# A change to a kernel

A Trainium2 kernel in raw Bass. Each change is traced through the code before it is run; then its result is given, and at the end why.

## The inputs

From the reference program:

~~~python
kernel_name = 'mk_conv_seq_d2_conv_nchw512_r2_3fd8e4'
~~~

The reference program's inputs, by name, type and shape:

~~~text
x: float32 [2, 256, 48, 48]
L0_conv_Wq: float32 [256, 256]
L0_conv_bq: float32 [256]
L0_conv_Wk: float32 [256, 256]
L0_conv_bk: float32 [256]
L0_conv_Wv: float32 [256, 256]
L0_conv_bv: float32 [256]
L0_conv_Wo: float32 [256, 256]
L0_conv_bo: float32 [256]
L0_conv_W1: float32 [1024, 256]
L0_conv_b1: float32 [1024]
L0_conv_g1: float32 [1024]
L0_conv_be1: float32 [1024]
L0_conv_W2: float32 [256, 1024]
L0_conv_b2: float32 [256]
L0_conv_g2: float32 [256]
L0_conv_be2: float32 [256]
L1_conv_g: float32 [1, 256, 1, 1]
L1_conv_w_qkv: float32 [768, 256]
L1_conv_w_out: float32 [256, 256]
L1_conv_b_out: float32 [256]
~~~

## The kernel

This version passes the check below. Parts that the changes do not touch are left out, as marked.

~~~python
from contextlib import ExitStack
import numpy as np
import concourse.bass as bass
from concourse import mybir
F32 = mybir.dt.float32
F32R = mybir.dt.float32r
I32 = mybir.dt.int32
ALU = mybir.AluOpType
ACT = mybir.ActivationFunctionType
AX = mybir.AxisListType
P = 128
B, C, N = 2, 256, 48 * 48
KC = C // P
HEADS, D = 8, 32
# ... lines 15 to 19 left out
BANK = 512
PAIR = 2 * P
PAIRS = N // PAIR
MCH = N // P
PRE = 6
PCOLS = N // PRE
PM = PCOLS // P
# ... lines 27 to 37 left out
NTG = len(TGROUPS)
def cols(start, n):
    return slice(start, start + n) if isinstance(start, int) else bass.ds(start, n)
class Tally:
    semaphore = None
def wait_alone(engine, semaphore, value):
    engine.wait_ge(semaphore, value)
    engine.sem_inc(Tally.semaphore, 1)
def constants(nc, ctx):
    sb = lambda name, shape, dt=F32: ctx.enter_context(nc.sbuf_tensor(name, shape, dt))
    k = {
        "ident": sb("ident", [P, P]),
        "ones": sb("ones", [P, P]),
        "ones_r": sb("ones_r", [P, P], F32R),
        "add_up": sb("add_up", [P, D]),
# ... lines 53 to 56 left out
    Tally.semaphore = ctx.enter_context(nc.semaphore("waits_alone"))
    with nc.Block() as block:
# ... lines 59 to 66 left out
        def _(dve):
            dve.memset(k["ones"][:, :], 1.0)
            dve.memset(k["ones_r"][:, :].bitcast(F32), 1.0)
            for quadrant in range(4):
                rows = slice(D * quadrant, D * quadrant + D)
# ... lines 72 to 74 left out
            for quadrant in range(4):
                rows = slice(D * quadrant, D * quadrant + D)
                dve.tensor_copy(k["add_up"][rows, :], k["ident"][rows, rows])
    return k
def over_steps(engine, step):
    with engine.Fori(0, HEADS) as h:
        for b in range(B):
            head = h * B + b
            with engine.Fori(0, PRE // 2) as half:
                for r in range(2):
                    step(head * PAIRS + half * 2 + r, half * 2 + r, (b + r) % 2, h, b, head)
            for i in range(PRE, PAIRS):
                step(head * PAIRS + i, i, (b + i) % 2, h, b, head)
class BankUses:
    def __init__(self, plain, preparing, before):
        self.plain, self.preparing, self.before = plain, preparing, before
        self.head = PRE * preparing + (PAIRS - PRE) * plain
    def __call__(self, head, i):
        if isinstance(i, int) and i >= PRE:
            return head * self.head + self.before + PRE * self.preparing + (i - PRE) * self.plain
        return head * self.head + self.before + i * self.preparing
def load_projections(sync, w_s, drams, h, loaded):
    for t, w in zip(w_s, drams):
# ... lines 98 to 107 stand in the diff
        self.k_raw, self.k_part = sb("k_raw", [P, PCOLS]), sb("k_part", [P, PCOLS], F32R)
        self.q_raw, self.q_part = sb("q_raw", [P, PAIR]), sb("q_part", [P, PAIR], F32R)
        self.k_stack = [sb(f"k_stack{n}", [P, N], F32R) for n in range(2)]
        self.q_stack = [sb(f"q_stack{n}", [P, PAIR], F32R) for n in range(2)]
        self.v_cols = sb("v_cols", [D, PCOLS])
        self.o_head = [sb(f"o_head{n}", [D, N]) for n in range(2)]
        self.bank = ctx.enter_context(nc.psum_tensor(name + "bank", [P, BANK], F32))
        self.x_loaded, self.bias_loaded = sem("x_loaded"), sem("bias_loaded")
        self.wq_loaded, self.wkv_loaded = sem("wq_loaded"), sem("wkv_loaded")
        self.buffers_set = sem("buffers_set")
        self.bank_filled, self.bank_kept = sem("bank_filled"), sem("bank_kept")
        self.k_stack_ready, self.q_stack_ready = sem("k_stack_ready"), sem("q_stack_ready")
        self.o_ready, self.o_stored = sem("o_ready"), sem("o_stored")
        self.pool_order = sem("pool_order")
# ... lines 122 to 124 left out
        if biases:
            sync.wait_ge(self.buffers_set, 1)
            for t, src in zip((self.bq_s, self.bk_s, self.bv_s), biases):
                for r in range(t.shape[0] // D):
                    sync.dma_start(t[D * r:D * r + D, 0:HEADS],
                                   src).then_inc(self.bias_loaded, 16)
    def load_and_store(self, sync, w_q, w_k, w_v, ao, wait_written):
        sync.sem_inc(self.o_stored, 32)
        def store(h, b):
            wait_written(h * B + b)
            sync.dma_start(ao.rearrange("(h d) n -> h d n", d=D)[h, :, b * N:b * N + N],
                           self.o_head[b][:, :]).then_inc(self.o_stored, 16)
        def per_head(h, h_next):
# ... lines 138 to 144 stand in the diff
            per_head(h, h + 1)
        per_head(HEADS - 1, HEADS - 1)
        sync.wait_ge(self.o_stored, 32 + 16 * HEAD_STEPS)
    def bank_free(self, pe, use):
        if not (isinstance(use, int) and use == 0):
            wait_alone(pe, self.bank_kept, use)
    def project(self, pe, use, out, weights, b, col, n):
        self.bank_free(pe, use)
        for kc in range(KC):
            last = pe.matmul(out, weights[:, kc, :], self.xs[:, kc, b, cols(col, n)],
                             start=kc == 0, stop=kc == KC - 1)
        last.then_inc(self.bank_filled, 1)
    def project_q(self, pe, use, b, i):
        self.project(pe, use, self.bank[:, 0:PAIR], self.wq_s, b, i * PAIR, PAIR)
    def project_k(self, pe, use, b, c):
        self.project(pe, use, self.bank[:, 0:PCOLS], self.wk_s, b, c * PCOLS, PCOLS)
    def project_v(self, pe, use, b, c):
        self.project(pe, use, self.bank[0:D, 0:PCOLS], self.wv_s, b, c * PCOLS, PCOLS)
    def turn_v(self, pe, use):
        self.bank_free(pe, use)
        for m in range(PM):
            last = pe.transpose(self.bank[:, D * m:D * m + D], self.v_cols[:, P * m:P * m + P],
                                self.cst["ident"][0:D, 0:D])
        last.then_inc(self.bank_filled, 1)
    def keep(self, act, use, out, rows, n, bias):
        wait_alone(act, self.bank_filled, use + 1)
        act.activation(out, self.bank[0:rows, 0:n], ACT.Identity, bias=bias).then_inc(self.bank_kept, 1)
    def keep_q(self, act, use, h, pairs_before):
        if not (isinstance(pairs_before, int) and pairs_before == 0):
            act.wait_ge(self.q_stack_ready, pairs_before)
        self.keep(act, use, self.q_raw[:, :], P, PAIR, self.bq_s[:, cols(h, 1)])
    def keep_k(self, act, use, h, chunks_before):
        if not (isinstance(chunks_before, int) and chunks_before == 0):
            act.wait_ge(self.k_stack_ready, chunks_before)
        self.keep(act, use, self.k_raw[:, :], P, PCOLS, self.bk_s[:, cols(h, 1)])
    def keep_v(self, act, use, h):
        self.keep(act, use, self.v_cols[:, :], D, PCOLS, self.bv_s[:, cols(h, 1)])
    def split(self, pool, raw, low, part, out, order, done):
        pool.tensor_scalar(part, raw, 0.0, low[:, 0:1], ALU.add, ALU.mult).then_inc(self.pool_order, 1)
        pool.wait_ge(self.pool_order, order)
        pool.tensor_tensor(out, raw, part.bitcast(F32), ALU.subtract).then_inc(done, 1)
    def split_k(self, pool, use, b, c, order):
        wait_alone(pool, self.bank_kept, use + 1)
        self.split(pool, self.k_raw[:, :], self.cst["k_low"], self.k_part[:, :],
                   self.k_stack[b][:, cols(c * PCOLS, PCOLS)], order, self.k_stack_ready)
    def split_q(self, pool, use, parity, order):
        wait_alone(pool, self.bank_kept, use + 1)
        self.split(pool, self.q_raw[:, :], self.cst["q_low"], self.q_part[:, :],
                   self.q_stack[parity][:, :], order, self.q_stack_ready)
def attention_top(nc, cst, xs, x, w_q, w_k, w_v, b_q, b_k, b_v, ao):
    ctx = ExitStack()
    with ctx:
# ... lines 197 to 203 stand in the diff
        probs_t = [sb(f"probs_t{n}", [P, MCH, P]) for n in range(2)]
        scratch = sb("scratch", [P, N])
        top8 = sb("top8", [P, 2, CHUNKS + 1, 8])
        cand = sb("cand", [P, 2, CAND])
        best = sb("best", [P, 2, TOPK])
        missed = sb("missed", [P, 2])
        flag, flag_t, flags = sb("flag", [P, D]), sb("flag_t", [P, D]), sb("flags", [1, P])
# ... lines 211 to 214 left out
        sums, one_by_sum = sb("sums", [P, 2]), sb("one_by_sum", [P, 2])
        diagonal = [sb(f"diagonal{n}", [P, P]) for n in range(2)]
        parts = sb("parts", [P, PAIR])
        ps_s = ctx.enter_context(nc.psum_tensor("a_ps_s", [P, 5 * BANK], F32))
        ps_t = [ctx.enter_context(nc.psum_tensor(f"a_ps_t{n}", [P, BANK], F32)) for n in range(2)]
        scores_done, scores_kept = sem("scores_done"), sem("scores_kept")
        kth_ready = sem("kth_ready")
        penalty_ready, masked_ready, probs_ready = sem("penalty_ready"), sem("masked_ready"), sem("probs_ready")
        turned, turned_kept = sem("turned"), sem("turned_kept")
        diagonal_ready = sem("diagonal_ready")
        v_projected, v_cols_kept, v_turned, v_kept = (sem("v_projected"), sem("v_cols_kept"), sem("v_turned"),
                                                      sem("v_kept"))
        tops_taken, dve_order = sem("tops_taken"), sem("dve_order")
        block = ctx.enter_context(nc.Block())
        @block.sync
        def _(sync):
            for b in range(B):
                for kc in range(KC):
                    sync.dma_start(xs[:, kc, b, :], x[b, kc * P:kc * P + P, :]).then_inc(sh.x_loaded, 16)
            sh.load_first(sync, w_q, w_k, w_v, (b_q, b_k, b_v))
            sh.load_and_store(sync, w_q, w_k, w_v, ao,
                              lambda head: sync.wait_ge(sh.bank_kept, uses(head, PAIRS)))
        @block.tensor
        def _(pe):
            def score(tile, u, parity, b, first=False):
                if not first:
                    pe.wait_ge(scores_kept, tile)
                for c, n in SCOLS:
                    last = pe.matmul(ps_s[:, c:c + n], sh.q_stack[parity][:, P * u:P * u + P],
                                     sh.k_stack[b][:, c:c + n], start=True, stop=True)
                last.then_inc(scores_done, 1)
            def turn(u, g):
                m0, n = TGROUPS[g]
                bank = ps_t[(NTG * u + g) % 2]
# ... lines 249 to 251 left out
                last.then_inc(turned, 1)
            def weigh(tile, u, g, b):
                pe.wait_ge(turned_kept, tile * NTG + g + 1)
                m0, n = TGROUPS[g]
                for m in range(m0, m0 + n):
                    rows = slice(D * (m % 4), D * (m % 4) + D)
                    last = pe.matmul(sh.bank[rows, P * u:P * u + P], v_s[b][:, m, :], probs_t[u][:, m, :],
                                     start=m < 4, stop=m + 4 >= MCH)
                return last
            pe.wait_ge(sh.x_loaded, 16 * B * KC)
            def project_v(b, c):
                for kc in range(KC):
                    last = pe.matmul(ps_t[0][0:D, 0:PCOLS], sh.wv_s[:, kc, :], xs[:, kc, b, cols(c * PCOLS, PCOLS)],
                                     start=kc == 0, stop=kc == KC - 1)
                last.then_inc(v_projected, 1)
            def turn_v(n):
                wait_alone(pe, v_cols_kept, n + 1)
                for m in range(PM):
                    last = pe.transpose(ps_t[1][:, D * m:D * m + D], sh.v_cols[:, P * m:P * m + P],
                                        cst["ident"][0:D, 0:D])
                last.then_inc(v_turned, 1)
# ... lines 273 to 281 left out
            pe.wait_ge(sh.k_stack_ready, PRE)
            for n in range(2):
                pe.wait_ge(sh.q_stack_ready, n + 1)
                for u in range(2):
                    score(2 * n + u, u, n, 0, first=n + u == 0)
            pe.wait_ge(sh.q_stack_ready, 3)
            score(4, 0, 0, 0)
            def step(pair, i, parity, h, b, head):
                use = uses(head, i)
                tail = isinstance(i, int)
# ... lines 292 to 311 left out
                for g in range(NTG):
# ... lines 313 to 315 left out
                    if g == 3:
                        if tail and i + 3 == PAIRS:
                            pe.wait_ge(sh.k_stack_ready, (head + 2) * PRE)
                        pe.wait_ge(sh.q_stack_ready, pair + 4)
# ... lines 320 to 327 left out
                last.then_inc(sh.bank_filled, 1)
                sh.bank_free(pe, use + 1)
                pe.matmul(sh.bank[0:D, 0:PAIR], cst["add_up"][:, :], parts[:, :], start=True,
                          stop=True).then_inc(sh.bank_filled, 1)
            over_steps(pe, step)
        @block.scalar
        def _(act):
            def keep_v_cols(h, n):
                wait_alone(act, v_projected, n + 1)
                act.activation(sh.v_cols[:, :], ps_t[0][0:D, 0:PCOLS], ACT.Identity,
                               bias=sh.bv_s[:, cols(h, 1)]).then_inc(v_cols_kept, 1)
            def keep_v(b, c, n):
                wait_alone(act, v_turned, n + 1)
                act.activation(v_s[b][:, cols(c * PM, PM), :],
                               ps_t[1][:, 0:PM * D].rearrange("p (m d) -> p m d", d=D),
                               ACT.Copy).then_inc(v_kept, 1)
            def keep_scores(tile, n):
                act.wait_ge(scores_done, tile + 1)
                act.activation(scores[n][:, :], ps_s[:, 0:N], ACT.Copy).then_inc(scores_kept, 1)
# ... lines 347 to 355 left out
            def exponentials(tile, u, parity):
                act.wait_ge(masked_ready, tile + 1)
                act.activation(probs[u][:, :], probs[u][:, :], ACT.Exp, scale=SCALE,
                               bias=minus_max[parity][:, u:u + 1], accum_out=sums[:, u:u + 1]
                               ).then_inc(probs_ready, 1)
            def keep_turned(tile, u, g):
                m0, n = TGROUPS[g]
                act.wait_ge(turned, tile * NTG + g + 1)
                act.activation(probs_t[u][:, m0:m0 + n, :],
                               ps_t[(NTG * u + g) % 2][:, 0:n * P].rearrange("p (m q) -> p m q", q=P),
                               ACT.Copy).then_inc(turned_kept, 1)
# ... lines 367 to 372 left out
            def step(pair, i, parity, h, b, head):
                use = uses(head, i)
                tail = isinstance(i, int)
# ... lines 376 to 397 left out
                act.wait_ge(sh.bank_filled, use + 1)
                act.activation(parts[:, :], sh.bank[:, 0:PAIR], ACT.Copy).then_inc(sh.bank_kept, 1)
                penalty(1, 1 - parity)
                wait_alone(act, sh.o_stored, 16 * (head + 1))
                wait_alone(act, sh.bank_filled, use + 2)
                act.activation(sh.o_head[b][:, cols(i * PAIR, PAIR)], sh.bank[0:D, 0:PAIR],
                               ACT.Copy).then_inc(sh.bank_kept, 1)
            over_steps(act, step)
        @block.gpsimd
        def _(pool):
# ... lines 408 to 413 left out
            def step(pair, i, parity, h, b, head):
                use = uses(head, i)
                tail = isinstance(i, int)
                splits = PRE + 3 + head * (PAIRS + PRE) + (PRE + i if tail else i * 2)
# ... lines 418 to 427 left out
        def _(dve):
# ... lines 429 to 443 left out
            def diagonals(u):
                dve.tensor_scalar(diagonal[u][:, :], cst["ident"][:, :], one_by_sum[:, u:u + 1], None,
                                  ALU.mult).then_inc(diagonal_ready, 1)
# ... lines 447 to 549 left out
def mlp(nc, cst, xs, ao, x1, w_o, b_o, w_1, b_1, g_1, be_1, w_2, b_2, g_2, be_2, g_rms):
    CW = BANK
    NCH = B * N // CW
    ctx = ExitStack()
    with ctx:
        sb = lambda name, shape, dt=F32: ctx.enter_context(nc.sbuf_tensor("m_" + name, shape, dt))
        sem = lambda name: ctx.enter_context(nc.semaphore("m_" + name))
# ... lines 557 to 570 left out
        first_ao_loaded, ao_loaded = sem("first_ao_loaded"), sem("ao_loaded")
        w1_loaded, w2_loaded, vec_loaded = sem("w1_loaded"), sem("w2_loaded"), sem("vec_loaded")
        proj_done, o_ready = sem("proj_done"), sem("o_ready")
        hid_done, hid_kept = sem("hid_done"), sem("hid_kept")
        var1_ready, dev1_ready, bn1_ready, bn_order = (sem("var1_ready"), sem("dev1_ready"), sem("bn1_ready"),
                                                       sem("bn_order"))
        relu_done, y_done, y_kept = sem("relu_done"), sem("y_done"), sem("y_kept")
        var2_ready, dev2_ready, bn2_ready = sem("var2_ready"), sem("dev2_ready"), sem("bn2_ready")
        y_scaled, x1_ready, x1_stored = sem("y_scaled"), sem("x1_ready"), sem("x1_stored")
        squares_ready, sums_done, norm_ready = sem("squares_ready"), sem("sums_done"), sem("norm_ready")
        xn_order, xn_ready = sem("xn_order"), sem("xn_ready")
# ... lines 582 to 605 left out
        def _(pe):
            def project(c):
                pe.wait_ge(o_ready, c)
# ... lines 609 to 613 left out
            def hidden(c):
                pe.wait_ge(o_ready, c + 1)
# ... lines 616 to 651 left out
        def _(act):
            act.sem_inc(hid_kept, 4)
            act.sem_inc(y_kept, KC)
            act.sem_inc(norm_ready, 1)
            act.wait_ge(vec_loaded, 16 * 8)
            with act.Fori(0, NCH) as c:
                for mt in range(MT):
                    act.wait_ge(hid_done, c * MT + mt + 1)
                    act.activation(hid[:, c, mt, :], ps_h[mt % 4][:, :], ACT.Identity,
                                   bias=vec["b_1"][:, mt:mt + 1]).then_inc(hid_kept, 1)
# ... lines 662 to 668 left out
            def keep_y(c):
                for oc in range(KC):
                    act.wait_ge(y_done, c * KC + KC)
                    act.activation(hid[:, c, oc, :], ps_o[:, oc, :], ACT.Identity,
                                   bias=vec["b_2"][:, oc:oc + 1]).then_inc(y_kept, 1)
# ... lines 674 to 693 left out
        def _(dve):
            def residual(c):
# ... lines 696 to 700 left out
                last.then_inc(o_ready, 1)
# ... lines 702 to 706 left out
            def batchnorm(blocks, stats, mean, gamma, beta, scale, shift, var_ready, dev_ready, ready, order):
# ... lines 708 to 710 left out
                dve.wait_ge(bn_order, order + 1)
                dve.tensor_scalar(mean[:, :, 1], mean[:, :, 1], BN_EPS, None, ALU.add).then_inc(var_ready, 1)
                dve.wait_ge(dev_ready, 1)
                dve.reciprocal(scale[:, :], mean[:, :, 1]).then_inc(bn_order, 1)
                dve.wait_ge(bn_order, order + 2)
                dve.tensor_tensor(scale[:, :], scale[:, :], gamma[:, :], ALU.mult).then_inc(bn_order, 1)
                dve.wait_ge(bn_order, order + 3)
                dve.tensor_tensor(shift[:, :], mean[:, :, 0], scale[:, :], ALU.mult).then_inc(bn_order, 1)
                dve.wait_ge(bn_order, order + 4)
                dve.tensor_tensor(shift[:, :], beta[:, :], shift[:, :], ALU.subtract).then_inc(ready, 1)
# ... lines 721 to 729 left out
            with dve.Fori(0, NCH) as c:
                for oc in range(KC):
                    dve.wait_ge(y_kept, c * KC + oc + 1 + KC)
                    dve.bn_stats(stats2[:, oc, cols(c * 6, 6)], hid[:, c, oc, :]).then_inc(xn_order, 1)
# ... lines 734 to 736 left out
            with dve.Fori(0, NCH) as c:
                dve.wait_ge(y_scaled, c + 1)
                dve.tensor_tensor(hid[:, c, 0:KC, :], hid[:, c, 0:KC, :], xf[:, :, cols(c * CW, CW)],
                                  ALU.add).then_inc(x1_ready, 1)
            base = NCH * KC
            with dve.Fori(0, NCH) as c:
# ... lines 743 to 746 left out
                dve.reciprocal(norm, norm).then_inc(xn_order, 1)
                dve.wait_ge(xn_order, base + c * 2 + 2)
                for kc in range(KC):
                    dve.scalar_tensor_tensor(xf[:, kc, cols(c * CW, CW)], hid[:, c, kc, :],
                                             vec["g_rms"][:, kc:kc + 1], norm, ALU.mult, ALU.mult)
            xn = xf[:, :, :]
            dve.drain()
            dve.tensor_scalar(xn, xn, float(C) ** 0.5, None, ALU.mult).then_inc(xn_ready, 1)
            dve.wait_ge(xn_ready, 1)
def attention_full(nc, cst, xs, w_q, w_k, w_v, ao):
    ctx = ExitStack()
    with ctx:
# ... lines 759 to 787 stand in the diff
                if not first:
                    pe.wait_ge(max_ready, tile)
                for c, n in SCOLS:
                    last = pe.matmul(ps_s[:, c:c + n], sh.q_stack[parity][:, P * u:P * u + P],
                                     sh.k_stack[b][:, c:c + n], start=True, stop=True)
                last.then_inc(scores_done, 1)
            def shifted(pair, g, parity, b):
                bank = ps_t[(parity + g) % 2]
                if g == 0:
                    pe.wait_ge(diagonal_ready, pair + 1)
                pe.wait_ge(expo_ready, pair * GROUPS + g + 1)
                for m in range(PER):
                    block_of_k = sh.k_stack[b][:, P * (PER * g + m):P * (PER * g + m) + P]
# ... lines 801 to 813 stand in the diff
                sh.project_v(pe, 3 * c + 1, 0, c)
                sh.turn_v(pe, 3 * c + 2)
            pe.wait_ge(sh.wq_loaded, 64)
            for n in range(2):
                sh.project_q(pe, 3 * PRE + n, 0, n)
            pe.wait_ge(sh.k_stack_ready, PRE)
# ... lines 820 to 874 stand in the diff
                               ACT.Exp, scale=SCALE).then_inc(expo_ready, 1)
            act.wait_ge(sh.buffers_set, 1)
# ... lines 877 to 961 stand in the diff
            def diagonals(pair, parity):
                dve.wait_ge(max_ready, 2 * pair + 2)
                for u in range(2):
                    last = dve.tensor_scalar(minus_max[parity][:, P * u:P * u + P], cst["ident"][:, :],
# ... lines 966 to 993 stand in the diff
    CHB = N // CW
    ctx = ExitStack()
    with ctx:
        sb = lambda name, shape, dt=F32: ctx.enter_context(nc.sbuf_tensor("o_" + name, shape, dt))
        sem = lambda name: ctx.enter_context(nc.semaphore("o_" + name))
        w, bias = sb("w", [P, KC, C]), sb("bias", [P, KC])
        a, y = sb("a", [P, KC, B * N]), sb("y", [P, KC, B * N])
        ps = ctx.enter_context(nc.psum_tensor("o_ps", [P, KC, BANK], F32))
        w_loaded, a_loaded = sem("w_loaded"), [sem(f"a_loaded{b}") for b in range(B)]
        proj_done, added, stored = sem("proj_done"), sem("added"), sem("stored")
        block = ctx.enter_context(nc.Block())
        @block.sync
        def _(sync):
            sync.dma_start(w[:, :, :], w_out.rearrange("(k p) o -> p k o", p=P)).then_inc(w_loaded, 16)
            sync.dma_start(bias[:, :], b_out).then_inc(w_loaded, 16)
            for b in range(B):
                for kc in range(KC):
                    for t, src in ((a, ao), (y, x1)):
                        sync.dma_start(t[:, kc, b * N:b * N + N],
# ... lines 1013 to 1029 stand in the diff
                                             a[:, kc, cols(c * CW + b * N, CW)], start=kc == 0, stop=kc == KC - 1)
                    last.then_inc(proj_done, 1)
        @block.vector
        def _(dve):
            dve.wait_ge(w_loaded, 32)
            for b in range(B):
                dve.wait_ge(a_loaded[b], 64)
                with dve.Fori(0, CHB) as c:
                    dve.wait_ge(proj_done, c + b * CHB + 1)
                    for oc in range(KC):
                        y_c = y[:, oc, cols(c * CW + b * N, CW)]
                        last = dve.scalar_tensor_tensor(y_c, ps[:, oc, 0:CW], bias[:, oc:oc + 1], y_c,
                                                        ALU.add, ALU.add)
                    last.then_inc(added, 1)
def build(nc, t, out, stop=None):
    ao0 = nc.dram_tensor("ao0", [C, B * N], F32).ap()
    x1 = nc.dram_tensor("x1", [C, B * N], F32).ap()
    ao1 = nc.dram_tensor("ao1", [C, B * N], F32).ap()
    ctx = ExitStack()
    with ctx:
        xs = ctx.enter_context(nc.sbuf_tensor("xs", [P, KC, B, N], F32))
        cst = constants(nc, ctx)
# ... lines 1052 to 1058 left out
def per_partition(v, rows=P):
# ... lines 1060 to 1087 left out
~~~

## The check

Each version is built for the chip and then run in the instruction-level simulator with its race detector on. The run must end, and the outputs must be finite and agree with the reference within bounds. A version can fail by a data race, a semaphore race, a deadlock, NaN or inf, wrong values, a read of memory that it has not written, or a refusal by the build. The simulator fills memory that was never written with NaN and refuses most reads of bytes that still belong to an earlier tile.

## Change 1, to the kernel above

~~~diff
--- before.py
+++ after.py
@@ -98,10 +98,10 @@
         for r in range(t.shape[2] // D):
             sync.dma_start(t[:, :, D * r:D * r + D], w[h]).then_inc(loaded, 16)
 class Shared:
-    def __init__(self, nc, ctx, cst, xs, name, ahead, uses):
+    def __init__(self, nc, ctx, cst, xs, name, ahead, uses, q_use):
         sb = lambda n, shape, dt=F32: ctx.enter_context(nc.sbuf_tensor(name + n, shape, dt))
         sem = lambda n: ctx.enter_context(nc.semaphore(name + n))
-        self.cst, self.xs, self.uses = cst, xs, uses
+        self.cst, self.xs, self.uses, self.q_use = cst, xs, uses, q_use
         self.ahead = ahead
         self.wq_s, self.wk_s, self.wv_s = sb("wq", [P, KC, 4 * D]), sb("wk", [P, KC, 4 * D]), sb("wv", [P, KC, D])
         self.bq_s, self.bk_s, self.bv_s = sb("bq", [P, HEADS + 1]), sb("bk", [P, HEADS + 1]), sb("bv", [D, HEADS + 1])
@@ -138,7 +138,7 @@
             sync.wait_ge(self.bank_filled, self.uses(h * B, PRE))
             load_projections(sync, (self.wk_s, self.wv_s), (w_k, w_v), h_next, self.wkv_loaded)
             store(h, 0)
-            sync.wait_ge(self.bank_filled, self.uses(h * B + 1, PAIRS - self.ahead - 1) + 1)
+            sync.wait_ge(self.bank_filled, self.uses(h * B + 1, PAIRS - self.ahead - 1) + self.q_use + 1)
             load_projections(sync, (self.wq_s,), (w_q,), h_next, self.wq_loaded)
             store(h, 1)
         with sync.Fori(0, HEADS - 1) as h:
@@ -197,7 +197,7 @@
         sb = lambda name, shape, dt=F32: ctx.enter_context(nc.sbuf_tensor("a_" + name, shape, dt))
         sem = lambda name: ctx.enter_context(nc.semaphore("a_" + name))
         uses = BankUses(plain=3, preparing=4, before=PRE + 3)
-        sh = Shared(nc, ctx, cst, xs, "a_", 3, uses)
+        sh = Shared(nc, ctx, cst, xs, "a_", 3, uses, 0)
         v_s = [sb(f"v{n}", [P, MCH, D]) for n in range(2)]
         scores = [sb(f"scores{n}", [P, N]) for n in range(4)]
         probs = [sb(f"probs{n}", [P, N]) for n in range(2)]
@@ -759,29 +759,30 @@
         sb = lambda name, shape, dt=F32: ctx.enter_context(nc.sbuf_tensor("b_" + name, shape, dt))
         sem = lambda name: ctx.enter_context(nc.semaphore("b_" + name))
         GROUPS, PER = MCH // 2, 2
-        uses = BankUses(plain=2, preparing=5, before=3 * PRE + 2)
-        sh = Shared(nc, ctx, cst, xs, "b_", 2, uses)
-        v_raw = sb("v_raw", [P, PM, D])
-        v_stack = [sb(f"v_stack{n}", [P, MCH, 3 * D], F32R) for n in range(2)]
+        ADDED_BY_POOL = 5
+        uses = BankUses(plain=3, preparing=6, before=3 * PRE + 3)
+        sh = Shared(nc, ctx, cst, xs, "b_", 3, uses, 2)
+        v_s = [sb(f"v{n}", [P, MCH, D]) for n in range(2)]
         expo = [sb(f"expo{n}", [P, MCH, PAIR]) for n in range(2)]
-        high, low = sb("high", [P, MCH, PAIR], F32R), sb("low", [P, MCH, PAIR], F32R)
+        pool_sum = [sb(f"pool_sum{n}", [P, PER, PAIR]) for n in range(2)]
+        dve_sum = [sb(f"dve_sum{n}", [P, PER, PAIR]) for n in range(2)]
         row_max = sb("row_max", [P, 2])
         minus_max = [sb(f"minus_max{n}", [P, PAIR], F32R) for n in range(2)]
-        av_high, av_low, av_sum = sb("av_high", [D, PAIR]), sb("av_low", [D, PAIR]), sb("av_sum", [D, PAIR])
-        rden = sb("rden", [D, PAIR])
+        parts = sb("parts", [P, 2, PAIR])
+        whole = sb("whole", [D, 2, PAIR])
+        one_by_sum = sb("one_by_sum", [D, PAIR])
         ps_s = ctx.enter_context(nc.psum_tensor("b_ps_s", [P, 5 * BANK], F32))
         ps_t = [ctx.enter_context(nc.psum_tensor(f"b_ps_t{n}", [P, PER, PAIR], F32)) for n in range(2)]
         scores_done, max_ready, diagonal_ready = sem("scores_done"), sem("max_ready"), sem("diagonal_ready")
         shifted_done, expo_ready = sem("shifted_done"), sem("expo_ready")
-        high_ready, low_ready = sem("high_ready"), sem("low_ready")
-        v_split = sem("v_split")
-        rden_ready = sem("rden_ready")
+        pool_added, dve_added = sem("pool_added"), sem("dve_added")
+        one_by_sum_ready = sem("one_by_sum_ready")
         block = ctx.enter_context(nc.Block())
         @block.sync
         def _(sync):
             sh.load_first(sync, w_q, w_k, w_v, None)
             sh.load_and_store(sync, w_q, w_k, w_v, ao,
-                              lambda head: sync.wait_ge(sh.o_ready, (head + 1) * PAIRS))
+                              lambda head: sync.wait_ge(sh.o_ready, (head + 1) * PAIRS + 1))
         @block.tensor
         def _(pe):
             def score(tile, u, parity, b, first=False):
@@ -801,13 +802,22 @@
                     pe.matmul(bank[:, m, :], cst["ones_r"][:, :], minus_max[parity][:, :], start=True, stop=False)
                     last = pe.matmul(bank[:, m, :], block_of_k, sh.q_stack[parity][:, :], start=False, stop=True)
                 last.then_inc(shifted_done, 1)
-            def weigh(pair, g, b):
-                pe.wait_ge(low_ready, pair * GROUPS + g + 1)
-                for m in range(PER * g, PER * g + PER):
-                    for part in (high, low):
-                        last = pe.matmul(sh.bank[0:3 * D, 0:PAIR], v_stack[b][:, m, :], part[:, m, :],
-                                         start=m == 0 and part is high, stop=m == MCH - 1 and part is low)
-                return last
+            def weigh(pair, groups, parity, b):
+                for g in groups:
+                    pe.wait_ge(expo_ready, pair * GROUPS + g + 3)
+                    for m in range(PER * g, PER * g + PER):
+                        rows = slice(D * (m % 4), D * (m % 4) + D)
+                        pe.matmul(sh.bank[rows, 0:PAIR], v_s[b][:, m, :], expo[parity][:, m, :],
+                                  start=m < 4, stop=m + 4 >= MCH)
+            def add_up_keys(pair, parity):
+                pe.wait_ge(pool_added, pair + 1)
+                pe.wait_ge(dve_added, pair + 1)
+                for n, t in enumerate((pool_sum[parity], dve_sum[parity])):
+                    for m in range(PER):
+                        quadrant = PER * n + m
+                        last = pe.matmul(sh.bank[D * quadrant:D * quadrant + D, PAIR:2 * PAIR],
+                                         cst["ones"][:, 0:D], t[:, m, :], start=True, stop=True)
+                last.then_inc(sh.bank_filled, 1)
             pe.wait_ge(sh.wkv_loaded, 80)
             for c in range(PRE):
                 sh.project_k(pe, 3 * c, 0, c)
@@ -820,55 +830,63 @@
             pe.wait_ge(sh.q_stack_ready, 1)
             for u in range(2):
                 score(u, u, 0, 0, first=u == 0)
-            for g in range(2):
+            sh.project_q(pe, 3 * PRE + 2, 0, 2)
+            pe.wait_ge(sh.q_stack_ready, 2)
+            for g in range(GROUPS):
                 shifted(0, g, 0, 0)
+                if g in (1, 5):
+                    score(2 + g // 5, g // 5, 1, 0)
             def step(pair, i, parity, h, b, head):
                 use = uses(head, i)
                 tail = isinstance(i, int)
-                last_step = tail and i == PAIRS - 1
-                next_b = 1 - b if last_step else b
+                b_1 = 1 - b if tail and i + 1 >= PAIRS else b
+                b_2 = 1 - b if tail and i + 2 >= PAIRS else b
+                next_shifted = lambda g: shifted(pair + 1, g, 1 - parity, b_1)
+                sh.bank_free(pe, use)
+                weigh(pair, range(0, 3), parity, b)
+                next_shifted(0)
+                weigh(pair, range(3, 6), parity, b)
+                next_shifted(1)
+                weigh(pair, range(6, 9), parity, b)
+                add_up_keys(pair, parity)
                 if tail and i + 2 == PAIRS:
+                    pe.wait_ge(sh.k_stack_ready, (head + 2) * PRE)
+                pe.wait_ge(sh.q_stack_ready, pair + 3)
+                score(2 * pair + 4, 0, parity, b_2)
+                next_shifted(2)
+                sh.bank_free(pe, use + 1)
+                pe.matmul(sh.bank[0:D, :], cst["add_up"][:, :], parts[:, :, :], start=True,
+                          stop=True).then_inc(sh.bank_filled, 1)
+                next_shifted(3)
+                if tail and i + 3 == PAIRS:
                     pe.wait_ge(sh.wq_loaded, 64 * (h + b + 1))
-                if tail and i + 2 >= PAIRS:
-                    sh.project_q(pe, use, 1 - b, i + 2 - PAIRS)
+                if tail and i + 3 >= PAIRS:
+                    sh.project_q(pe, use + 2, 1 - b, i + 3 - PAIRS)
                 else:
-                    sh.project_q(pe, use, b, i + 2)
-                shifted(pair, 2, parity, b)
-                if last_step:
-                    pe.wait_ge(sh.k_stack_ready, (head + 2) * PRE)
-                pe.wait_ge(sh.q_stack_ready, pair + 2)
-                score(2 * pair + 2, 0, 1 - parity, next_b)
-                shifted(pair, 3, parity, b)
+                    sh.project_q(pe, use + 2, b, i + 3)
+                next_shifted(4)
+                score(2 * pair + 5, 1, parity, b_2)
                 if not tail:
                     pe.wait_ge(sh.wkv_loaded, 80 * (h + b + 1))
-                    sh.project_k(pe, use + 1, 1 - b, i)
-                shifted(pair, 4, parity, b)
-                if not tail:
-                    sh.project_v(pe, use + 2, 1 - b, i)
-                shifted(pair, 5, parity, b)
-                if not tail:
-                    sh.turn_v(pe, use + 3)
-                score(2 * pair + 3, 1, 1 - parity, next_b)
-                sh.bank_free(pe, use + 1 if tail else use + 4)
-                pe.wait_ge(v_split, (head + 1) * PRE)
-                weigh(pair, 0, b)
-                for g in range(6, GROUPS):
-                    shifted(pair, g, parity, b)
-                    weigh(pair, 2 * g - 11, b)
-                    weigh(pair, 2 * g - 10, b)
-                for g in range(2):
-                    shifted(pair + 1, g, 1 - parity, next_b)
-                weigh(pair, 7, b)
-                weigh(pair, 8, b).then_inc(sh.bank_filled, 1)
+                    sh.project_k(pe, use + 3, 1 - b, i)
+                next_shifted(5)
+                if not tail:
+                    sh.project_v(pe, use + 4, 1 - b, i)
+                next_shifted(6)
+                if not tail:
+                    sh.turn_v(pe, use + 5)
+                next_shifted(7)
+                next_shifted(8)
             over_steps(pe, step)
         @block.scalar
         def _(act):
             act.sem_inc(expo_ready, 2)
+            act.sem_inc(sh.o_ready, 1)
             def keep_turned_v(use, b, c):
                 wait_alone(act, sh.bank_filled, use + 1)
-                turned = sh.bank[:, 0:PM * D].rearrange("p (m d) -> p m d", d=D)
-                act.activation(v_stack[b][:, cols(c * PM, PM), 0:D], turned, ACT.Copy)
-                act.activation(v_raw[:, :, :], turned, ACT.Copy).then_inc(sh.bank_kept, 1)
+                act.activation(v_s[b][:, cols(c * PM, PM), :],
+                               sh.bank[:, 0:PM * D].rearrange("p (m d) -> p m d", d=D),
+                               ACT.Copy).then_inc(sh.bank_kept, 1)
             def exponentials(pair, g, parity):
                 act.wait_ge(shifted_done, pair * GROUPS + g + 1)
                 act.activation(expo[parity][:, PER * g:PER * g + PER, :], ps_t[(parity + g) % 2][:, :, :],
@@ -877,85 +895,75 @@
             for c in range(PRE):
                 sh.keep_k(act, 3 * c, 0, c)
                 sh.keep_v(act, 3 * c + 1, 0)
-                if c:
-                    act.wait_ge(v_split, c)
                 keep_turned_v(3 * c + 2, 0, c)
-            for n in range(2):
+            for n in range(3):
                 sh.keep_q(act, 3 * PRE + n, 0, n)
-            for g in range(2):
+            for g in range(GROUPS):
                 exponentials(0, g, 0)
             def step(pair, i, parity, h, b, head):
                 use = uses(head, i)
                 tail = isinstance(i, int)
-                sh.keep_q(act, use, h + b if tail and i + 2 >= PAIRS else h, pair + 2)
-                exponentials(pair, 2, parity)
-                exponentials(pair, 3, parity)
-                if not tail:
-                    sh.keep_k(act, use + 1, h + b, (head + 1) * PRE + i)
-                exponentials(pair, 4, parity)
-                if not tail:
-                    sh.keep_v(act, use + 2, h + b)
-                exponentials(pair, 5, parity)
-                if not tail:
-                    act.wait_ge(v_split, (head + 1) * PRE + i)
-                    keep_turned_v(use + 3, 1 - b, i)
-                for g in range(6, GROUPS):
-                    exponentials(pair, g, parity)
-                for g in range(2):
-                    exponentials(pair + 1, g, 1 - parity)
-                act.wait_ge(sh.o_ready, pair)
-                act.wait_ge(sh.bank_filled, (use + 1 if tail else use + 4) + 1)
-                for n, t in enumerate((av_high, av_low, av_sum)):
-                    last = act.activation(t[:, :], sh.bank[D * n:D * n + D, 0:PAIR], ACT.Copy)
-                last.then_inc(sh.bank_kept, 1)
+                next_exponentials = lambda g: exponentials(pair + 1, g, 1 - parity)
+                next_exponentials(0)
+                next_exponentials(1)
+                act.wait_ge(sh.bank_filled, use + 1)
+                act.activation(parts[:, :, :], sh.bank[:, :], ACT.Copy).then_inc(sh.bank_kept, 1)
+                next_exponentials(2)
+                act.wait_ge(sh.o_ready, pair + 1)
+                act.wait_ge(sh.bank_filled, use + 2)
+                act.activation(whole[:, :, :], sh.bank[0:D, :], ACT.Copy).then_inc(sh.bank_kept, 1)
+                next_exponentials(3)
+                sh.keep_q(act, use + 2, h + b if tail and i + 3 >= PAIRS else h, pair + 3)
+                next_exponentials(4)
+                if not tail:
+                    sh.keep_k(act, use + 3, h + b, (head + 1) * PRE + i)
+                next_exponentials(5)
+                if not tail:
+                    sh.keep_v(act, use + 4, h + b)
+                next_exponentials(6)
+                if not tail:
+                    keep_turned_v(use + 5, 1 - b, i)
+                next_exponentials(7)
+                next_exponentials(8)
             over_steps(act, step)
+        def add_groups(engine, added, total, pair, groups, parity):
+            engine.wait_ge(expo_ready, pair * GROUPS + groups[1] + 3)
+            for g in groups[1:]:
+                block_of = lambda n: expo[parity][:, PER * n:PER * n + PER, :]
+                before = block_of(groups[0]) if g == groups[1] else total[parity][:, :, :]
+                if g != groups[1]:
+                    engine.wait_ge(expo_ready, pair * GROUPS + g + 3)
+                last = engine.tensor_tensor(total[parity][:, :, :], before, block_of(g), ALU.add)
+            last.then_inc(added, 1)
         @block.gpsimd
         def _(pool):
-            def split_v(use, b, c):
-                wait_alone(pool, sh.bank_kept, use + 1)
-                v_high = v_stack[b][:, cols(c * PM, PM), 0:D]
-                pool.tensor_tensor(v_stack[b][:, cols(c * PM, PM), D:2 * D], v_raw[:, :, :],
-                                   v_high.bitcast(F32), ALU.subtract).then_inc(v_split, 1)
-            def low_part(pair, g, parity):
-                pool.wait_ge(high_ready, pair * GROUPS + g + 1)
-                blocks = slice(PER * g, PER * g + PER)
-                pool.tensor_tensor(low[:, blocks, :], expo[parity][:, blocks, :], high[:, blocks, :].bitcast(F32),
-                                   ALU.subtract).then_inc(low_ready, 1)
+            def add_up(pair, parity):
+                add_groups(pool, pool_added, pool_sum, pair, range(ADDED_BY_POOL), parity)
             for c in range(PRE):
                 sh.split_k(pool, 3 * c, 0, c, c + 1)
-                split_v(3 * c + 2, 0, c)
             for n in range(2):
                 sh.split_q(pool, 3 * PRE + n, n, PRE + n + 1)
+            add_up(0, 0)
+            pool.wait_ge(shifted_done, GROUPS)
+            sh.split_q(pool, 3 * PRE + 2, 0, PRE + 3)
             def step(pair, i, parity, h, b, head):
                 use = uses(head, i)
                 tail = isinstance(i, int)
-                order = PRE + 2 + head * (2 * PAIRS + PRE) + (PRE + i * 2 if tail else i * 3)
-                for g in range(4):
-                    low_part(pair, g, parity)
-                if not tail:
-                    sh.split_k(pool, use + 1, 1 - b, i, order + 1)
-                for g in range(4, 6):
-                    low_part(pair, g, parity)
-                if not tail:
-                    split_v(use + 3, 1 - b, i)
-                    order = order + 1
-                for g in range(6, GROUPS):
-                    low_part(pair, g, parity)
-                pool.wait_ge(shifted_done, pair * GROUPS + GROUPS)
-                sh.split_q(pool, use, parity, order + 1)
-                pool.wait_ge(rden_ready, pair + 1)
-                pool.tensor_tensor(av_high[:, :], av_high[:, :], av_low[:, :], ALU.add).then_inc(sh.pool_order, 1)
-                pool.wait_ge(sh.pool_order, order + 2)
+                splits = PRE + 3 + head * (PAIRS + PRE) + (PRE + i if tail else i * 2)
+                add_up(pair + 1, 1 - parity)
+                pool.wait_ge(one_by_sum_ready, pair + 1)
                 pool.wait_ge(sh.o_stored, 16 * (head + 1))
-                pool.tensor_tensor(sh.o_head[b][:, cols(i * PAIR, PAIR)], av_high[:, :], rden[:, :],
+                pool.tensor_tensor(sh.o_head[b][:, cols(i * PAIR, PAIR)], whole[:, 0, :], one_by_sum[:, :],
                                    ALU.mult).then_inc(sh.o_ready, 1)
+                if not tail:
+                    sh.split_k(pool, use + 3, 1 - b, i, splits + 1)
+                pool.wait_ge(shifted_done, (pair + 2) * GROUPS)
+                sh.split_q(pool, use + 2, 1 - parity, splits + (1 if tail else 2))
             over_steps(pool, step)
         @block.vector
         def _(dve):
-            def high_part(pair, g, parity):
-                dve.wait_ge(expo_ready, pair * GROUPS + g + 3)
-                blocks = slice(PER * g, PER * g + PER)
-                dve.tensor_copy(high[:, blocks, :], expo[parity][:, blocks, :]).then_inc(high_ready, 1)
+            def add_up(pair, parity):
+                add_groups(dve, dve_added, dve_sum, pair, range(ADDED_BY_POOL, GROUPS), parity)
             def maximum(tile, u):
                 dve.wait_ge(scores_done, tile + 1)
                 dve.tensor_reduce(row_max[:, u:u + 1], ps_s[:, 0:N], AX.X, ALU.max).then_inc(max_ready, 1)
@@ -966,28 +974,21 @@
                                              row_max[:, u:u + 1], -1.0, ALU.mult, ALU.mult)
                 last.then_inc(diagonal_ready, 1)
             for t in (sh.bq_s, sh.bk_s, sh.bv_s):
-                dve.memset(t[:, :], 0.0)
-            for t in v_stack:
-                last = dve.memset(t[:, :, 2 * D:3 * D].bitcast(F32), 1.0)
+                last = dve.memset(t[:, :], 0.0)
             last.then_inc(sh.buffers_set, 1)
-            for u in range(2):
-                maximum(u, u)
-            diagonals(0, 0)
+            for pair in range(2):
+                for u in range(2):
+                    maximum(2 * pair + u, u)
+                diagonals(pair, pair)
+            add_up(0, 0)
             def step(pair, i, parity, h, b, head):
                 use = uses(head, i)
-                tail = isinstance(i, int)
-                dve.wait_ge(sh.bank_filled, use)
-                for g in range(3):
-                    high_part(pair, g, parity)
-                maximum(2 * pair + 2, 0)
-                for g in range(3, 6):
-                    high_part(pair, g, parity)
-                maximum(2 * pair + 3, 1)
-                diagonals(pair + 1, 1 - parity)
-                for g in range(6, GROUPS):
-                    high_part(pair, g, parity)
-                dve.wait_ge(sh.bank_kept, (use + 1 if tail else use + 4) + 1)
-                dve.reciprocal(rden[:, :], av_sum[:, :]).then_inc(rden_ready, 1)
+                maximum(2 * pair + 4, 0)
+                wait_alone(dve, sh.bank_kept, use + 2)
+                dve.reciprocal(one_by_sum[:, :], whole[:, 1, :]).then_inc(one_by_sum_ready, 1)
+                maximum(2 * pair + 5, 1)
+                diagonals(pair + 2, parity)
+                add_up(pair + 1, 1 - parity)
             over_steps(dve, step)
 def output(nc, xs, ao, x1, w_out, b_out, out):
     CW = N // PRE
@@ -1013,17 +1014,18 @@
                                        src[kc * P:kc * P + P, b * N:b * N + N]).then_inc(a_loaded[b], 16)
             for b in range(B):
                 with sync.Fori(0, CHB) as c:
-                    sync.wait_ge(added, c + b * CHB + 1)
+                    sync.wait_ge(added, c + b * CHB + 2)
                     sync.dma_start(out[b].rearrange("(k p) n -> p k n", p=P)[:, :, cols(c * CW, CW)],
                                    y[:, :, cols(c * CW + b * N, CW)]).then_inc(stored, 16)
             sync.wait_ge(stored, 16 * B * CHB)
         @block.tensor
         def _(pe):
+            pe.sem_inc(added, 1)
             pe.wait_ge(w_loaded, 32)
             for b in range(B):
                 pe.wait_ge(a_loaded[b], 64)
                 with pe.Fori(0, CHB) as c:
-                    pe.wait_ge(added, c + b * CHB)
+                    pe.wait_ge(added, c + b * CHB + 1)
                     for oc in range(KC):
                         for kc in range(KC):
                             last = pe.matmul(ps[:, oc, 0:CW], w[:, kc, P * oc:P * oc + P],
~~~

### Trace

1. Hunks in order.
 - `Shared.__init__` gains `q_use`. The `wq` reload wait in `per_head` adds it.
 - `attention_top` passes 0.
 - `attention_full` setup: `uses` becomes plain 3, preparing 6, before 3*PRE+3, with ahead 3. `v_stack`, `v_raw`, `high` and `low` go; `v_s`, `pool_sum`, `dve_sum`, `parts`, `whole` and `one_by_sum` come, with `pool_added`, `dve_added` and `one_by_sum_ready`.
 - PE: `weigh` goes into four quadrants, `add_up_keys` is new, and the prologue and step are reordered one pair ahead.
 - ACT: `o_ready` is seeded by 1, and `parts` and `whole` are evacuated.
 - Pool and DVE: the shared `add_groups` sums blocks of `expo`. Pool writes `o_head`, and DVE takes the reciprocal of `whole[:, 1, :]`.
 - `output`: PE seeds `added` by 1, and its waits shift by 1.

2. Bank use counts. A preparing step fills the bank for the weighted sum (use), add_up (use+1), q (use+2), k (use+3), v (use+4) and turned v (use+5), six in all. A tail step makes the first three. The prologue makes 18 + 3 = 21 = `before`. ACT keeps in the same order: parts, whole, q, k, v, turned v. Counts agree.

3. Weight reloads. Does `sync` overwrite `wq` too early? With ahead 3 the wait is at i = 5, at its starting use + 2 + 1, so `project_q` for pair 8 of b = 1 has completed. The next user is i = 6, behind `wq_loaded, 64 * (h + b + 1)`; for h = 0, b = 1 that is 128, the second load. For `wkv`, `uses(h * B, PRE)` is the count after the six preparing steps. Both close.

4. `expo` slots. At pair = 4 ACT writes pair 5 into `expo[1]`, which held pair 3. It waits on `shifted_done`, 5*9+1. PE issued that `shifted` after `weigh(3)` and `add_up_keys(3)`, and the latter waited for `pool_added` and `dve_added` of 4. The Trainium skill's TensorE page states that matmuls complete in program order, so all three readers are finished. The two `ps_t` banks alternate under `expo_ready` seeded by 2: index n waits for the exponentials of n-2. Closed.

5. `q_stack` and scores. Step pair splits q of pair+3 into `q_stack[1 - parity]`, whose last reader is `shifted(pair + 1, 8)`; Pool waits `(pair + 2) * GROUPS`. PE then waits `q_stack_ready, pair + 3` before scoring pair+2. Prologue tiles 2 and 3 wait for `max_ready` 2 and 3, which DVE supplies. At i = 7, `(head + 2) * PRE` covers the next `k_stack`. Closed.

6. PSUM bits. `weigh` uses columns 0:256, with start for m < 4, one start per quadrant. `add_up_keys` starts again in the same bank, clearing bits but not data, and only after the last `weigh`. Nothing accumulates into 0:256 afterwards, so both halves survive. The four quadrant totals are summed by `add_up`. Closed.

7. `whole` and `one_by_sum`. ACT waits `o_ready, pair + 1`; with the seed that means Pool finished pair-1, which itself followed DVE's reciprocal. DVE waits `bank_kept, use + 2`, which includes that ACT write. The seed comes before any Pool increment, since Pool's first depends on ACT's `whole`. `output`'s seed of `added` likewise precedes DVE's first increment through `proj_done`. Closed.

8. Shapes and space. `parts[:, :, :]` is [128, 2, 256] against `sh.bank[:, :]` at [128, 512]; both contain 512 elements and the matmul output is one full bank. Whether the builder demands equal ranks is not printed, so nothing rests on it. SBUF shrinks: `high` and `low` alone freed 36,864 bytes per partition, more than the new tiles take. PSUM stays 5 + 2 + 1 = 8 banks.

9. Inside `add_groups`, DVE, pair 0: groups are 5, 6, 7, 8.
 - g = 6: `total = block_of(5) + block_of(6)`, writing `dve_sum[0]`, with no increment attached.
 - g = 7: `engine.wait_ge(expo_ready, pair * GROUPS + g + 3)`, that is 10, then a `tensor_tensor` whose `before` is `total[parity][:, :, :]`, the tile just written.
 - g = 8: the same again, with wait value 11. Only this one carries `then_inc(added, 1)`.
 Does any wait order g = 7's read after g = 6's write? `expo_ready` is incremented by ACT's exponentials alone; group 7's exponential depends on `shifted`, not on DVE's sum. No semaphore records completion of g = 6, and no drain or other DVE instruction stands between.

10. Does issue order on one engine suffice? The Trainium skill's VectorE page states that the pipeline flush does not make a same-engine read-after-write safe: with no semaphore between two consecutive operations, stale data was read. The kernel treats it so elsewhere: `dve.wait_ge(bn_order, order + 3)` between `scale` and its reader, `pool.wait_ge(self.pool_order, order)` inside `split`, and `dve.drain()` before `xn`. The new chain has no counterpart.

11. Pool runs the same chain over groups 0 to 4, with three unordered reads of `pool_sum`. Each core reads partitions it wrote itself, so the GPSIMD page's warning about a different core does not apply directly; this half is weaker, but DVE's does not depend on it.

12. Could the wait on `expo_ready` cover the DVE write by transitivity? In the prologue PE's `shifted(0, 7)` waits for an earlier `expo_ready` and for scores, and score 3 waits for `max_ready` 3, which DVE raises before `add_up`. None waits for `dve_added` before `add_up_keys`. In a later step `next_shifted(7)` of pair+1 follows only the `dve_added` of pair. The suspicion therefore stands on every schedule.

13. Ranking. Counts, reloads and slot reuse close, and no cycle appears in the traced waits. The unordered read-after-write on `dve_sum[0]` occurs already in the prologue's `add_up(0, 0)`, with the `pool_sum` chain beside it. A race detector should report it before any output is compared. The forecast is a data race, with a builder refusal over operand ranks as a small remainder.

Verdict before the run: it fails with a data race (chance of passing: 12 in 100).

### Result

The version failed with a data race.

~~~text
RaceCondition: Single-core race (core 0)
READ(b_pool_sum0) without proper synchronization with prior op WRITE(b_pool_sum0) which is Pool instruction #811, but this READ is only synchronized with Pool instructions through #810.
Prior Instruction I-9008 :  PL TensorTensor wait:S[b_expo_ready]>=4 out=[dt.float32@b_pool_sum0_set:[[512, 128], [1, 512]]] in=[dt.float32@b_expo0_set:[[4608, 128], [1, 512]], dt.float32@b_expo0_set+512:[[4608, 128], [1, 512]]] op=AluOpType.add 
Current Instruction I-9010 :  PL TensorTensor wait:S[b_expo_ready]>=5 out=[dt.float32@b_pool_sum0_set:[[512, 128], [1, 512]]] in=[dt.float32@b_pool_sum0_set:[[512, 128], [1, 512]], dt.float32@b_expo0_set+1024:[[4608, 128], [1, 512]]] op=AluOpType.add 
~~~

## Trying a fix

Steps 9 and 11 found this: I-9008 (`b_expo_ready` >= 4) is Pool's g = 1 write of `b_pool_sum0`, I-9010 (>= 5) the unordered g = 2 read, synchronized only through #810, not #811. Both engines need each partial sum's completion counted and awaited in `add_groups`.

~~~diff
--- before.py
+++ after.py
@@ -811,6 +811,6 @@
                                   start=m < 4, stop=m + 4 >= MCH)
             def add_up_keys(pair, parity):
-                pe.wait_ge(pool_added, pair + 1)
-                pe.wait_ge(dve_added, pair + 1)
+                pe.wait_ge(pool_added, (pair + 1) * (ADDED_BY_POOL - 1))
+                pe.wait_ge(dve_added, (pair + 1) * (GROUPS - ADDED_BY_POOL - 1))
                 for n, t in enumerate((pool_sum[parity], dve_sum[parity])):
                     for m in range(PER):
@@ -934,6 +934,6 @@
                 if g != groups[1]:
                     engine.wait_ge(expo_ready, pair * GROUPS + g + 3)
-                last = engine.tensor_tensor(total[parity][:, :, :], before, block_of(g), ALU.add)
-            last.then_inc(added, 1)
+                    engine.wait_ge(added, pair * (len(groups) - 1) + (g - groups[1]))
+                engine.tensor_tensor(total[parity][:, :, :], before, block_of(g), ALU.add).then_inc(added, 1)
         @block.gpsimd
         def _(pool):
~~~

Each sum after a pair's first now waits for the previous sum's increment. Pool makes 4 increments a pair and DVE 3, which the PE waits match. Pool's first increment for the next pair may precede PE's wait, but it follows the counted ones on the same engine, as `low_ready` did before the change. The main risk is a second fault hidden behind this early race, in the reordered steps or in `output`. Chance of passing: 77 in 100.

The patched version failed with a semaphore race.

~~~text
SemaphoreRace: Pool (I-10830) waits for semaphore $166 b_o_stored >= 64, which can be met by SP (I-6145) (incremented it to 64) and also by SP (I-6124) (incremented it to 80): on hardware the wait may pass after either.
~~~

### A second try, on top of the first

The first fault is gone; a second one it hid now shows. Pool's wait for 64 on `b_o_stored` is `16 * (head + 1)` at head 3: the seed of 32 plus the stores of heads 0 and 1. Head 2's store brings 80. That store waits only for `o_ready`, so it follows neither this wait nor head 1's store, whose DMA engines may still be running. Before the change, PE's `wkv_loaded` wait preceded the bank fill that Pool's `o_stored` wait followed; the reload is issued behind head 1's store, which likely hid the gap. The change moves that wait behind the `add_up` matmul. `store` must await all earlier stores first. Mending `store` covers every head and both attentions; moving PE's wait back would rest on DMA queue order.

~~~diff
--- before.py
+++ after.py
@@ -133,4 +133,5 @@
         def store(h, b):
             wait_written(h * B + b)
+            sync.wait_ge(self.o_stored, (h * B + b) * 16 + 32)
             sync.dma_start(ao.rearrange("(h d) n -> h d n", d=D)[h, :, b * N:b * N + N],
                            self.o_head[b][:, :]).then_inc(self.o_stored, 16)
~~~

Store number head now starts only after 32 + 16 * head increments, which are the seed and every earlier store. Each later increment is thus ordered after those that Pool's wait counts. No deadlock follows, since the wait needs only DMAs already issued. It also lands in `attention_top`, where the count is the same. The remaining risk is a third fault in later code such as `output`, or wrong values. Chance of passing: 80 in 100.

The patched version passed the check.

The run confirms both orders together: the first patch's partial sums were tested alone only as far as the second race, and the final version was not run on a chip. The patch cures both faults. It gives up overlap between two stores, also in `attention_top`, which had passed. "Waits only for `o_ready`" is false: before `store(h, 0)`, `sync` also passes `sync.wait_ge(self.bank_filled, self.uses(h * B, PRE))`, which puts head 2's store after neither Pool's wait nor head 1's store.

## Why change 1 failed

Before the change, `high_part` and `low_part` write separate blocks, which the engine that wrote them does not read back, and the sum into `av_high` is awaited through `pool_order`. With a running sum, each add needs the previous add's completion, on one engine too.

The second fault falls under another rule. For a wait for at least a count of DMAs on one semaphore, unless its engine already knows that count to be reached, a DMA's increment it did not count must be ordered after the wait, or after the increments it counted. The Trainium skill's DMA page gives the reason: when two DMAs in flight share a semaphore, the later one's early engine completions can fill the earlier one's count.

The chip is unclear for the sums. Pool's operands share one start partition, so each core reads only what it wrote; the GPSIMD page's warning is of a core that reads partitions which a different core wrote. For DVE, the VectorE page measured stale same-engine reads with no semaphore, such as a tile's tail. Here a 512-element tile is re-read in the same order, which was not run on a chip.

The trace in hindsight. The right cause of the first fault, reached in steps 9 to 11. The DVE pair is the same code, not named by the message; the patched version orders it too.

The trace missed the second fault. It names "slot reuse" as closed in step 13, but checks no wait on `o_stored`, which guards the reuse of `o_head`. Step 3 follows the weight reloads and does not ask what else their waits had ordered.

Step 9 is false in "`expo_ready` is incremented by ACT's exponentials alone": `act.sem_inc(expo_ready, 2)` adds 2 as well, still from ACT, so the finding holds.

The result settles that the build accepted the operand ranks left open in step 8, and that the checker flags the Pool half.

To carry over. When a change adds into one tile over consecutive instructions of one engine, each of which reads the tile back, check that each read is ordered after the write before it, by a semaphore that the write raises or by a drain; a wait on the producer of the other operand does not order the accumulator, unless that producer's increment can itself come only after the previous add has completed. When a change moves a wait, check which other waits relied on the order that it gave, above all where several DMAs share one semaphore.
